# A change to a kernel

A Trainium2 kernel in raw Bass. Each change is traced through the code before it is run; then its result is given, and at the end why.

## The inputs

From the reference program:

~~~python
kernel_name = 'mk_conv_preact_d2_conv_nhwc512_r2_d96499'
~~~

The reference program's inputs, by name, type and shape:

~~~text
x: float32 [8, 48, 48, 256]
L0_conv_W_in: float32 [256, 1024]
L0_conv_conv_k: float32 [3, 3, 1, 512]
L0_conv_W_xproj: float32 [512, 40]
L0_conv_W_dt: float32 [8, 512]
L0_conv_b_dt: float32 [512]
L0_conv_A_log: float32 [16]
L0_conv_Dskip: float32 [512]
L0_conv_W_dtN: float32 [512, 16]
L0_conv_b_dtN: float32 [16]
L0_conv_ln_g: float32 [512]
L0_conv_ln_b: float32 [512]
L0_conv_W_out: float32 [512, 256]
L0_conv_b_out: float32 [256]
L1_conv_W: float32 [256, 256]
L1_conv_b: float32 [256]
~~~

## The kernel

This version passes the check below. Parts that the changes do not touch are left out, as marked.

~~~python
from contextlib import ExitStack
import concourse.bass as bass
from concourse import mybir
F32 = mybir.dt.float32
BF16 = mybir.dt.bfloat16
ALU = mybir.AluOpType
ACT = mybir.ActivationFunctionType
B, H, W, C = 8, 48, 48, 256
D, NS, RANK = 512, 16, 8
GROUP = 8
P = 128
CH, DC = C // P, D // P
ROWS = 8
T = ROWS * W
K = H // ROWS
NT = T // P
HW = H * W
HALO = (ROWS + 2) * W
# ... lines 19 to 26 stand in the diff
NHT = 4
# ... lines 28 to 69 stand in the diff
        out += {14: [(TIN, "gm0")], 15: [(TIN, "gv0")]}.get(s, [])
    return out
def does(b, k):
    if not isinstance(b, int):
        return {"main", PRE, POST, L1, TIN, GN1}
    kinds = set()
    if 0 <= b < B:
        kinds.add("main")
    if 0 <= b * K + k + 1 < B * K:
        kinds.add(PRE)
    if 0 <= b * K + k - 1 < B * K:
        kinds.add(POST)
    if 1 <= b <= B:
        kinds |= {L1, GN1}
    if -1 <= b < B - 1:
        kinds.add(TIN)
    return kinds
def bank_turns():
    turns, fills = {}, [0] * NWORK
    for b in range(-1, B + 1):
        for k in range(K):
            n = 0
# ... lines 92 to 100 stand in the diff
    back = 0
    while k < 0:
        k, back = k + K, back + 1
    if isinstance(b, int):
        return TURNS.get((b - back, k, name))
    known = {i: TURNS[i - back, k, name] for i in range(1, B - 1) if (i - back, k, name) in TURNS}
    bank, last = known[B - 2]
    growth = last - known[B - 3][1]
    assert all(known[i] == (bank, last - (B - 2 - i) * growth) for i in known)
    assert last - (B - 3) * growth >= 0
    return bank, b * growth + (last - (B - 2) * growth)
def vssm_lif_kernel(nc, x, w_in, conv_k, w_xproj, w_dt, b_dt, a_log, dskip, w_dtn, b_dtn, ln_g, ln_b,
                    w_out, b_out, w1, b1, out):
    ctx = ExitStack()
    with ctx:
        def sb(name, shape, dt=F32):
            return ctx.enter_context(nc.sbuf_tensor(name, shape, dt))
        def sem(name):
            return ctx.enter_context(nc.semaphore(name))
        ident = sb("ident", [P, P])
        group_mean = sb("group_mean", [P, P])
        win = sb("win", [P, CH, 2 * D])
        taps = sb("taps", [P, DC, TAPS])
# ... lines 124 to 126 left out
        wx = sb("wx", [P, DC, RANK + 2 * NS])
        wxp = sb("wxp", [P, DC, XP_ROWS])
# ... lines 129 to 132 left out
        bdt = sb("bdt", [P, DC])
        neg_a = sb("neg_a", [P, NS])
# ... lines 135 to 137 left out
        wo = sb("wo", [P, DC, C])
        bo = sb("bo", [P, CH])
# ... lines 140 to 145 left out
        img = sb("img", [P, 2, CH, HW])
# ... lines 147 to 150 left out
        xc = sb("xc", [P, 2, DC, T])
        dt = sb("dt", [P, 2, DC, T])
        xb = sb("xb", [P, DC, T])
        xp = sb("xp", [XP_ROWS, T])
        ct = sb("ct", [P, 2, NT * NS])
        bprod = sb("bprod", [XP_ROWS, T])
        bparts = sb("bparts", [XP_ROWS, 2, T], BF16)
        bbc = sb("bbc", [P, 3, T])
        decay = sb("decay", [P, 2, DC, T])
# ... lines 160 to 168 left out
        ln_rs = sb("ln_rs", [P, NT])
        ln_mr = sb("ln_mr", [P, NT])
        ln_nb = sb("ln_nb", [P, NT])
        gn_st = [sb(f"gn_st{w}", [P, CH, K * 6]) for w in range(2)]
# ... lines 173 to 181 left out
        work = ctx.enter_context(nc.psum_tensor("work", [P, NWORK, 512], F32))
        ht = ctx.enter_context(nc.psum_tensor("ht", [P, NHT, 512], F32))
        s_w = sem("weights_loaded")
        s_w1 = sem("w1_loaded")
        s_set_pool = sem("constants_by_pool")
        s_set_dve = sem("constants_by_dve")
        s_set_act = sem("constants_by_act")
        s_setp = sem("w1_transposed")
        filled = [sem(f"work_bank{i}_filled") for i in range(NWORK)]
        emptied = [sem(f"work_bank{i}_emptied") for i in range(NWORK)]
        s_xin = sem("x_tile_loaded")
        s_gst = [sem(f"gn{w}_stats") for w in range(2)]
        s_gag = [sem(f"gn{w}_channel_means") for w in range(2)]
        s_gdv = [sem(f"gn{w}_by_dve") for w in range(2)]
# ... lines 196 to 205 stand in the diff
        s_ht = sem("states_transposed")
        s_y = sem("y_accumulated")
        s_carry = sem("carry_saved")
        s_lnst = sem("ln_stats")
# ... lines 210 to 215 stand in the diff
        s_out = sem("out_tile_stored")
        s_edge = sem("xn_edge_zeroed")
        s_hold = {e: sem(f"{e}_wait_held") for e in ("pool", "act", "dve")}
        block = ctx.enter_context(nc.Block())
        def need(eng, s, value):
            if not isinstance(value, int) or value > 0:
                eng.wait_ge(s, value)
        def hold(name, eng, b):
            if not isinstance(b, int):
                eng.sem_inc(s_hold[name], 1)
        def await_filled(eng, b, k, name):
            at = turn(b, k, name)
            if at is not None:
                eng.wait_ge(filled[at[0]], at[1] + 1)
                return at[0]
        def await_emptied(eng, b, k, name):
            at = turn(b, k, name)
            if at is not None:
                eng.wait_ge(emptied[at[0]], at[1] + 1)
        def claim(pe, b, k, name):
            i, before = turn(b, k, name)
            need(pe, emptied[i], before)
            return i
        def img_par(b, d=0):
            return (b + d + 2) % 2
# ... lines 241 to 296 left out
        def _(pool):
# ... lines 298 to 321 left out
            for c in range(DC):
                g.tensor_scalar(skip_diag[:, c, :], ident[:, :], skip[:, c:c + 1], None, ALU.mult)
                for t in range(TAPS):
                    last = g.tensor_scalar(conv_diag[:, c, t, :], ident[:, :], taps[:, c, t:t + 1], None, ALU.mult)
            last.then_inc(s_set_pool, 1)
            def scale_input(w, e, b, k):
                await_emptied(pool, b, k, f"gv{w}")
                g.tensor_tensor(gn_rs[w][:, :], gn_ve[w][:, :], half_neg[:, 0:CH], ALU.pow).then_inc(s_gpl[w], 1)
                pool.wait_ge(s_gpl[w], e * 3 + 1)
                g.tensor_tensor(gn_mr[w][:, :], gn_mu[w][:, :], gn_rs[w][:, :], ALU.mult).then_inc(s_gpl[w], 1)
                pool.wait_ge(s_gpl[w], e * 3 + 2)
                hold("pool", pool, b)
                g.tensor_scalar(gn_nb[w][:, :], gn_mr[w][:, :], -1.0, 0.0, ALU.mult, ALU.add).then_inc(s_gpl[w], 1)
            def zero_edges(b, k):
                k1 = (k + 1) % K
                if k1 in (0, K - 1):
                    await_filled(pool, b, k - 1, f"z{DC - 1}")
                    hold("pool", pool, b)
                    edge = slice(0, W) if k1 == 0 else slice(HALO - W, HALO)
                    g.memset(xn[:, k1 % 3, :, edge], 0.0).then_inc(s_edge, 1)
            def scan_input(b, k, n, ahead):
                kq = (k + ahead) % K
# ... lines 344 to 350 stand in the diff
                                bbc[:, j, :].unsqueeze(1).to_broadcast([P, DC, T]),
# ... lines 352 to 377 stand in the diff
                p0 = (k - 1) % 2
                for s in range(NS):
                    if s == 0 and PRE in do:
                        zero_edges(b, k)
                    if s < NS - 1 and "main" in do:
                        scan_input(b, k, s + 1, 0)
                    if s == NS - 1 and PRE in do:
                        scan_input(b, k, 0, 1)
# ... lines 386 to 414 stand in the diff
                    if s == 3 and k == 1 and GN1 in do:
                        await_filled(pool, b, 1 - K, "b1")
                        pool.wait_ge(s_setp, 1)
                        await_filled(pool, b, 3 - K, "l5_1")
                        scale_input(1, b - 1, b, k)
                        pool.wait_ge(s_gpl[1], (b - 1) * 3 + 3)
                        hold("pool", pool, b)
                        for h in range(CH):
                            last = g.tensor_scalar(w1s[:, h, :], w1t[:, h, :], gn_rs[1][:, h:h + 1], 0.0,
                                                   ALU.mult, ALU.add)
                        last.then_inc(s_w1s, 1)
            walk(pool, iteration)
        @block.scalar
        def _(act):
# ... lines 429 to 432 left out
            a.activation(neg_a[:, :], a_raw[:, :], ACT.Exp).then_inc(s_set_act, 1)
            def iteration(b, k):
                do = does(b, k)
                q0, q1 = b * K + k - 1, b * K + k + 1
                k1 = (k + 1) % K
                p0, p1 = (k - 1) % 2, k1 % 2
                main, pre, post = "main" in do, PRE in do, POST in do
                def bank_copy(name, dst, cols, rows=P, view=lambda v: v, func=ACT.Copy, **kw):
                    i = await_filled(act, b, k, name)
# ... lines 442 to 447 stand in the diff
                        act.wait_ge(s_gpl[0], (b + d) * 3 + 3)
                        await_filled(act, b, k - 1, f"z{DC - 1}")
                        hold("act", act, b)
                        lo = k1 * T - W
                        r0, r1 = (W if k1 == 0 else 0), (HALO - W if k1 == K - 1 else HALO)
                        for h in range(CH):
# ... lines 454 to 470 stand in the diff
                            continue
                        if name[:2] == "bb":
                            n = int(name[2:])
                            i = (q1 if n < 2 else q1 - 1) * NS + n
# ... lines 475 to 480 stand in the diff
                                await_filled(act, b, k - 1, "cv3")
                            if c == 1:
                                await_filled(act, b, k - 1, "cv1")
                            if c == 2:
                                await_filled(act, b, k - 1, "cv2")
                            if c == 3:
# ... lines 487 to 505 stand in the diff
                            await_filled(act, b, k, f"bt{DC - 1}")
                            bank_copy(name, yg[:, c, :], T, func=ACT.Identity,
                                          bias=beta[:, c:c + 1], scale=gamma[:, c:c + 1])
                        elif name[0] == "z":
                            c = int(name[1:])
                            if c == 0:
                                if pre:
                                    act.wait_ge(s_dt, q1 + 1)
                                else:
                                    await_filled(act, b, k - 1, "wo1")
                            bank_copy(name, zs[:, c, :], T, func=ACT.Silu)
                            silu = True
                        elif name[:2] == "yi":
                            m = int(name[2:])
                            need(act, s_yz, (q1 - 1) * DC)
                            bank_copy(name, y[:, p1, m, :], D)
                        elif name[:2] == "ti":
                            kc, h = int(name[2]), int(name[4])
                            if not (isinstance(b, int) and b < 1):
                                act.wait_ge(s_lif, ((b - 1) * K + kc) * 6 + 6)
                            bank_copy(name, img[:, img_par(b, 1), h, kc * T:(kc + 1) * T], T)
                        elif name[:2] == "to":
                            kc, half = int(name[2]), int(name[4])
                            if half == 0:
                                act.wait_ge(s_out, ((b - 1) * K + kc) * 16 + 16)
                            dst = ot[:, 0:2, :] if half == 0 else ot[:, 2:3, :]
                            n = 2 if half == 0 else 1
# ... lines 533 to 550 stand in the diff
            v = nc.vector
            dve.wait_ge(s_w, N_W)
            dve.wait_ge(s_set_pool, 3)
            r1, r2, r3 = PART_ROW
            for r in PART_ROW:
# ... lines 556 to 561 stand in the diff
            dve.wait_ge(s_set_act, 1)
            dve.wait_ge(s_set_dve, 2)
            v.tensor_scalar(neg_a[:, :], neg_a[:, :], -1.0, None, ALU.mult).then_inc(s_set_dve, 1)
            def channel_means(w, e):
                dve.wait_ge(s_gst[w], (e + 1) * CH * K)
                hold("dve", dve, e)
                for h in range(CH):
                    v.bn_aggr(gn_mv[w][:, h, :], gn_st[w][:, h, :]).then_inc(s_gag[w], 1)
            def group_deviation(w, e, b, k):
                i = await_filled(dve, b, k, f"gm{w}")
                v.tensor_copy(gn_mu[w][:, :], work[:, i, 0:CH]).then_inc(emptied[i], 1)
                await_emptied(dve, b, k, f"gm{w}")
                v.tensor_tensor(gn_dm[w][:, :], gn_mv[w][:, :, 0], gn_mu[w][:, :], ALU.subtract).then_inc(s_gdv[w], 1)
                dve.wait_ge(s_gdv[w], e * 3 + 1)
                v.tensor_tensor(gn_sq[w][:, :], gn_dm[w][:, :], gn_dm[w][:, :], ALU.mult).then_inc(s_gdv[w], 1)
                dve.wait_ge(s_gdv[w], e * 3 + 2)
                v.tensor_tensor(gn_dv[w][:, :], gn_sq[w][:, :], gn_mv[w][:, :, 1], ALU.add).then_inc(s_gdv[w], 1)
            def group_variance(w, b, k):
                i = await_filled(dve, b, k, f"gv{w}")
                v.tensor_scalar(gn_ve[w][:, :], work[:, i, 0:CH], GN_EPS, None, ALU.add).then_inc(emptied[i], 1)
            def lif(b, k, kc):
                il = (b - 1) * K + kc
                par = img_par(b, -1)
                cols = slice(kc * T, (kc + 1) * T)
                if kc == 0:
                    await_emptied(dve, b, 1, "b1")
                await_filled(dve, b, {0: 3 - K, 1: 1, 2: 1, 3: 2, 4: 2, 5: 3}[kc], f"to{(kc - 1) % K}_1")
                for h in range(CH):
                    i = await_filled(dve, b, k, f"l{kc}_{h}")
                    v.scalar_tensor_tensor(out=ob[:, h, :], in0=work[:, i, 0:T], scalar=b1s[:, h:h + 1],
                                           in1=volt[:, h, cols], op0=ALU.add, op1=ALU.subtract).then_inc(emptied[i], 1)
                for h in range(CH):
                    await_emptied(dve, b, k, f"l{kc}_{h}")
                    v.scalar_tensor_tensor(out=volt[:, h, cols], in0=ob[:, h, :], scalar=0.5,
                                           in1=volt[:, h, cols], op0=ALU.mult, op1=ALU.add).then_inc(s_lif, 1)
# ... lines 597 to 603 left out
            def accumulate(b, k, n, before):
# ... lines 605 to 607 left out
                for m in range(NT):
# ... lines 609 to 616 left out
                    v.scalar_tensor_tensor(out=y[:, kq % 2, m, :], in0=ht[:, j, :],
                                           scalar=ct[:, kq % 2, m * NS + n:m * NS + n + 1],
                                           in1=y[:, kq % 2, m, :], op0=ALU.mult, op1=ALU.add).then_inc(s_y, 1)
            def iteration(b, k):
# ... lines 621 to 625 left out
                for s in range(NS):
                    i = (b * K + k) * NS + s
                    j = (k * NS + s) % 3
                    if main:
                        dve.wait_ge(s_dec, i + 1)
                        dve.wait_ge(s_u, i + 1)
                        if k > 0:
                            dve.wait_ge(s_carry, (b * (K - 1) + k - 1) * NS + s + 1)
                        for c in range(DC):
                            first = 0.0 if k == 0 else carry[:, c, s:s + 1]
                            last = v.tensor_tensor_scan(st[:, j, c, :], decay[:, s % 2, c, :], st[:, j, c, :],
                                                        first, ALU.mult, ALU.add)
                        last.then_inc(s_scan, 1)
                    if s > 0 and main:
                        accumulate(b, k, s - 1, 0)
                    if s == 0 and post:
                        accumulate(b, k, NS - 1, 1)
                    if main and k < K - 1:
                        dve.wait_ge(s_scan, i + 1)
                        v.tensor_copy(carry[:, :, s], st[:, j, :, T - 1]).then_inc(s_carry, 1)
                    if s == 0 and post:
                        for m in range(NT):
                            dve.wait_ge(s_y, (q0 * NS + NS - 1) * 3 + m + 1)
                            v.bn_stats(ln_st[:, m, :], y[:, p0, m, :]).then_inc(s_lnst, 1)
                        for m in range(NT):
                            dve.wait_ge(s_lnst, q0 * NT + m + 1)
                            hold("dve", dve, b)
# ... lines 653 to 686 stand in the diff
                            v.bn_stats(gn_st[0][:, h, kc * 6:kc * 6 + 6],
                                       img[:, img_par(b, 1), h, kc * T:(kc + 1) * T]).then_inc(s_gst[0], 1)
                    if k == 4 and TIN in do:
                        if s == 13:
                            channel_means(0, b + 1)
                        if s == 14:
                            group_deviation(0, b + 1, b, k)
                        if s == 15:
                            group_variance(0, b, k)
                    if k == 1 and GN1 in do:
# ... lines 697 to 702 left out
                    if k == 1 and s == 5 and GN1 in do:
                        jw = await_filled(dve, b, k, "b1")
                        v.tensor_tensor(b1s[:, :], work[:, jw, 0:CH], b1c[:, :], ALU.add).then_inc(emptied[jw], 1)
            walk(dve, iteration)
        @block.tensor
        def _(pe):
# ... lines 709 to 711 left out
            for hi in range(CH):
                for ho in range(CH):
                    last = t.transpose(ht[:, 0, hi * C + ho * P:hi * C + (ho + 1) * P],
                                       w1s[:, ho, hi * P:(hi + 1) * P], ident[:, :])
            last.then_inc(s_setp, 1)
            pe.wait_ge(s_set_dve, 2)
            pe.wait_ge(s_set_pool, 4)
            def conv(b, k, c, lo, hi):
                i = turn(b, k, f"cv{c}")[0]
                if lo == 0:
                    await_emptied(pe, b, k, f"xh{c}")
                    claim(pe, b, k, f"cv{c}")
                for tap in range(lo, hi):
                    dy, dx = divmod(tap, 3)
                    last = t.matmul(work[:, i, 0:T].rearrange("p (r w) -> p r w", w=W), conv_diag[:, c, tap, :],
                                    xhp[:, c % 3, dy:dy + ROWS, dx:dx + W], start=tap == 0, stop=tap == TAPS - 1)
                if hi == TAPS:
                    last.then_inc(filled[i], 1)
            def iteration(b, k):
                do = does(b, k)
                q0, q1 = b * K + k - 1, b * K + k + 1
                k1 = (k + 1) % K
                p0, p1 = (k - 1) % 2, k1 % 2
# ... lines 735 to 757 stand in the diff
                            c = int(name[2:])
                            pe.wait_ge(s_xn, q1 + 1)
                            if c == 0 and k1 == 0:
                                pe.wait_ge(s_edge, (b + 1) * 2 + 1)
                            if c == 0 and k1 == K - 1:
                                pe.wait_ge(s_edge, b * 2 + 2)
                            for h in range(CH):
                                last = t.matmul(work[:, i, 0:HALO], win[:, h, c * P:(c + 1) * P], xn[:, xn1, h, :],
                                                start=h == 0, stop=h == CH - 1)
                        elif name[0] == "z":
                            c = int(name[1:])
                            for h in range(CH):
                                last = t.matmul(work[:, i, 0:T], win[:, h, D + c * P:D + (c + 1) * P],
                                                xn[:, xn0, h, W:W + T], start=h == 0, stop=h == CH - 1)
                        elif name == "xp":
                            await_emptied(pe, b, k, f"cv{DC - 1}")
                            for c in range(DC):
# ... lines 775 to 784 stand in the diff
                            last = t.matmul(work[:, i, 0:T], wdt[:, c * P:(c + 1) * P], xp[:, :], start=True, stop=True)
                        elif name == "dn":
                            pe.wait_ge(s_dt, q1 + 1)
                            for c in range(DC):
                                last = t.matmul(work[0:XP_ROWS, i, 0:T], wnp[:, c, :], dt[:, p1, c, :],
# ... lines 790 to 796 stand in the diff
                        elif name[:2] == "wo":
                            h = int(name[2:])
                            for c in range(DC):
                                pe.wait_ge(s_yz, q0 * DC + c + 1)
                                last = t.matmul(work[:, i, 0:T], wo[:, c, h * P:(h + 1) * P], zs[:, c, :],
                                                start=c == 0, stop=c == DC - 1)
                        elif name[:2] == "yi":
                            m = int(name[2:])
                            for c in range(DC):
                                last = t.matmul(work[:, i, c * P:(c + 1) * P], xc[:, p1, c, m * P:(m + 1) * P],
                                                skip_diag[:, c, :], start=True, stop=True)
                        elif name[:2] == "ti":
                            kc, h = int(name[2]), int(name[4])
                            pe.wait_ge(s_xin, ((b + 1) * K + kc + 1) * 16)
                            for m in range(NT):
                                last = t.transpose(work[:, i, m * P:(m + 1) * P], xin[:, m, h * P:(h + 1) * P],
                                                   ident[:, :])
                        elif name[0] == "l":
                            kc, h = int(name[1]), int(name[3])
                            pe.wait_ge(s_w1s, b)
                            for hi in range(CH):
                                last = t.matmul(work[:, i, 0:T], w1s[:, hi, h * P:(h + 1) * P],
                                                img[:, img_par(b, -1), hi, kc * T:(kc + 1) * T],
                                                start=hi == 0, stop=hi == CH - 1)
                        elif name[:2] == "to":
                            kc, half = int(name[2]), int(name[4])
                            pe.wait_ge(s_lif, ((b - 1) * K + kc) * 6 + 4)
                            for m in ((0, 1) if half == 0 else (2,)):
                                for h in range(CH):
                                    o = (m - 2 * half) * C + h * P
                                    last = t.transpose(work[:, i, o:o + P], ob[:, h, m * P:(m + 1) * P],
                                                       ident[:, :])
                        elif name == "b1":
                            pe.wait_ge(s_gpl[1], (b - 1) * 3 + 3)
                            for ho in range(CH):
                                for hi in range(CH):
                                    last = t.matmul(work[:, i, ho:ho + 1], w1t[:, hi, ho * P:(ho + 1) * P],
                                                    gn_nb[1][:, hi:hi + 1], start=hi == 0, stop=hi == CH - 1)
                        elif name[:2] == "gm":
                            w = int(name[2])
                            e = b + 1 if w == 0 else b - 1
                            pe.wait_ge(s_gag[w], e * CH + CH)
                            last = t.matmul(work[:, i, 0:CH], group_mean[:, :], gn_mv[w][:, :, 0], start=True, stop=True)
                        elif name[:2] == "gv":
                            w = int(name[2])
                            e = b + 1 if w == 0 else b - 1
# ... lines 843 to 848 stand in the diff
                        pe.wait_ge(s_scan, i + 1)
                        for m in range(NT):
                            need(pe, s_y, 3 * i + m - NHT + 1)
                            for c in range(DC):
                                last = t.transpose(ht[:, (3 * s + m) % NHT, c * P:(c + 1) * P],
                                                   st[:, j, c, m * P:(m + 1) * P], ident[:, :])
                            last.then_inc(s_ht, 1)
            walk(pe, iteration)
# ... lines 857 to 860 left out
def kernel(**inputs):
# ... lines 862 to 867 left out
    for name in _INS:
        a = _np.ascontiguousarray(inputs[name])
        arrays[f"in_{name}_dram"] = a
        args.append(nc.dram_tensor(f"in_{name}_dram", a.shape, _mybir.dt.from_np(a.dtype), kind="ExternalInput").ap())
    for i, (shape, dtype) in enumerate(_OUTS):
        dt = _mybir.dt.from_np(_np.dtype(dtype))
        args.append(nc.dram_tensor(f"out_{i}_dram", shape, dt, kind="ExternalOutput").ap())
# ... lines 875 to 878 left out
~~~

## The check

Each version is built for the chip and then run in the instruction-level simulator with its race detector on. The run must end, and the outputs must be finite and agree with the reference within bounds. A version can fail by a data race, a semaphore race, a deadlock, NaN or inf, wrong values, a read of memory that it has not written, or a refusal by the build. The simulator fills memory that was never written with NaN and refuses most reads of bytes that still belong to an earlier tile.

## Change 1, to the kernel above

~~~diff
--- before.py
+++ after.py
@@ -19,8 +19,8 @@
 WP = W + 2
 TAPS = 9
 LN_EPS = GN_EPS = 1e-5
-EXP_CAP = float(2 ** 60)
 PART_ROW = (0, 64, 96)
+C_ROW = NS
 DT_ROW = 32
 XP_ROWS = PART_ROW[2] + NS
 NWORK = 4
@@ -28,42 +28,34 @@
 PRE, POST, L1, TIN, GN1 = "pre", "post", "l1", "tin", "gn1"
 L1_CHUNKS = {1: (0, 1), 2: (2, 3), 3: (4, 5)}
 TIN_CHUNKS = {2: (0, 1), 3: (2, 3), 4: (4, 5)}
-CONV_PARTS = {2: [(0, 0, 7)], 3: [(0, 7, 9), (1, 0, 5)], 4: [(1, 5, 9), (2, 0, 3)],
-              5: [(2, 3, 9), (3, 0, 1)], 6: [(3, 1, 9)]}
+CONV_PARTS = {0: [(0, 0, 1)], 1: [(0, 1, 4)], 2: [(0, 4, 9)], 3: [(1, 0, 3)], 4: [(1, 3, 9)],
+              5: [(2, 0, 6)], 6: [(2, 6, 9), (3, 0, 3)], 7: [(3, 3, 9)]}
+CONV_BANK = NWORK - 1
+AFTER_CONV = 8
 def groups(k, s):
     out = []
     if s < 14:
         out.append(("main", f"bb{s + 2}"))
-    if s == 0:
-        out += [(PRE, "xh0"), (PRE, "xh1")]
-    if s == 1:
-        out.append((PRE, "xh2"))
-    if s == 4:
-        out.append((PRE, "xh3"))
-    for d, lo, _ in CONV_PARTS.get(s, ()):
-        if lo == 0:
-            out.append((PRE, f"cv{d}"))
-    if s == 7:
-        out += [(PRE, "xp"), (PRE, "ct"), (PRE, "dt0"), (PRE, "dt1")]
-    if s == 8:
-        out += [(PRE, "dt2"), (PRE, "dt3")]
-    if s == 9:
-        out += [(POST, f"bt{d}") for d in range(DC)]
-    if s == 11:
-        out.append((PRE, "dn"))
-    if s == 12:
-        out += [(POST, f"z{d}") for d in range(DC)]
-    if s == 14:
-        out += [(POST, "wo0"), (POST, "wo1"), (PRE, "bb0")]
-    if s == 15:
-        out += [(PRE, "bb1"), (PRE, "yi0"), (PRE, "yi1"), (PRE, "yi2")]
+    out += {
+        0: [(PRE, "xh0"), (PRE, "xh1")],
+        1: [(PRE, "xh2")],
+        3: [(PRE, "xh3")],
+        8: [(PRE, "xp")],
+        9: [(PRE, "ct")] + [(PRE, f"dt{c}") for c in range(DC)],
+        10: [(POST, f"bt{c}") for c in range(DC)],
+        11: [(POST, f"z{c}") for c in range(DC)],
+        12: [(PRE, "dn")],
+        13: [(POST, "wo0")],
+        14: [(POST, "wo1"), (PRE, "bb0")],
+        15: [(PRE, "bb1"), (PRE, "yi0"), (PRE, "yi1"), (PRE, "yi2")],
+    }.get(s, [])
     if k in L1_CHUNKS:
         a, b = L1_CHUNKS[k]
         out += {8: [(L1, f"l{a}_0"), (L1, f"l{a}_1")], 10: [(L1, f"to{a}_0"), (L1, f"to{a}_1")],
-                11: [(L1, f"l{b}_0"), (L1, f"l{b}_1")], 13: [(L1, f"to{b}_0"), (L1, f"to{b}_1")]}.get(s, [])
+                13: [(L1, f"l{b}_0"), (L1, f"l{b}_1")], 15: [(L1, f"to{b}_0"), (L1, f"to{b}_1")]}.get(s, [])
     if k in TIN_CHUNKS:
         a, b = TIN_CHUNKS[k]
-        out += {6: [(TIN, f"ti{a}_0"), (TIN, f"ti{a}_1")], 12: [(TIN, f"ti{b}_0"), (TIN, f"ti{b}_1")]}.get(s, [])
+        out += {9: [(TIN, f"ti{a}_0"), (TIN, f"ti{a}_1")], 12: [(TIN, f"ti{b}_0"), (TIN, f"ti{b}_1")]}.get(s, [])
     if k == 1:
         out += {1: [(GN1, "gm1")], 2: [(GN1, "gv1")], 4: [(GN1, "b1")]}.get(s, [])
     if k == 4:
@@ -92,9 +84,14 @@
             for s in range(NS):
                 for kind, name in groups(k, s):
                     if kind in does(b, k):
-                        turns[b, k, name] = (n % NWORK, fills[n % NWORK])
-                        fills[n % NWORK] += 1
+                        i = n % (CONV_BANK if s < AFTER_CONV else NWORK)
+                        turns[b, k, name] = (i, fills[i])
+                        fills[i] += 1
                     n += 1
+                for c, lo, _ in CONV_PARTS.get(s, ()):
+                    if lo == 0 and PRE in does(b, k):
+                        turns[b, k, f"cv{c}"] = (CONV_BANK, fills[CONV_BANK])
+                        fills[CONV_BANK] += 1
     return turns
 TURNS = bank_turns()
 def turn(b, k, name):
@@ -196,10 +193,10 @@
         s_gpl = [sem(f"gn{w}_scale_and_shift") for w in range(2)]
         s_xn = sem("xn_ready")
         s_exp = sem("dt_exp")
-        s_cap = sem("dt_capped")
         s_ln = sem("dt_log")
         s_dt = sem("dt_ready")
-        s_split = sem("b_split")
+        s_cast = sem("b_part_cast")
+        s_rest = sem("b_rest_left")
         s_dec = sem("decay_ready")
         s_u = sem("scan_input_ready")
         s_scan = sem("scans_done")
@@ -210,6 +207,7 @@
         s_lnmv = sem("ln_mean_var")
         s_lnve = sem("ln_var_eps")
         s_lnp = sem("ln_by_pool")
+        s_yn = sem("y_normed")
         s_yz = sem("y_gated")
         s_w1s = sem("w1_scaled")
         s_lif = sem("lif_steps")
@@ -344,7 +342,12 @@
                 i = (b * K + k + ahead) * NS + n
                 j = (kq * NS + n) % 3
                 await_emptied(pool, b, k - 1 if n == 1 else k, f"bb{n}")
-                need(pool, s_y, 3 * (i - 2))
+                need(pool, s_ht, NT * (i - 2))
+                back = 3 - n if n < 3 else 0
+                kk = k + ahead - (1 if back else 0)
+                if kk % K < K - 1:
+                    images = b if kk >= 0 else b - 1
+                    need(pool, s_carry, (images * (K - 1) + kk) * NS + (n - 3) % NS + 1)
                 if n == 0:
                     await_emptied(pool, b, k, f"cv{DC - 1}")
                 g.tensor_tensor(st[:, j, :, :], xc[:, kq % 2, :, :],
@@ -352,26 +355,13 @@
                                 ALU.mult).then_inc(s_u, 1)
             def split(b, k):
                 q1 = b * K + k + 1
-                kq = (k + 1) % K
-                par = kq % 2
-                await_emptied(pool, b, k, "dn")
-                await_filled(pool, b, k - 1, f"bb{NS - 1}")
-                _, r2, r3 = PART_ROW
-                hold("pool", pool, b)
-                g.tensor_copy(bparts[:, par, :], bprod[:, :]).then_inc(s_split, 1)
-                pool.wait_ge(s_split, q1 * 5 + 1)
-                g.tensor_tensor(bprod[r2:XP_ROWS, :], bprod[r2:XP_ROWS, :], bparts[r2:XP_ROWS, par, :],
-                                ALU.subtract).then_inc(s_split, 1)
-                pool.wait_ge(s_split, q1 * 5 + 2)
-                hold("pool", pool, b)
-                g.tensor_copy(bparts[r2:XP_ROWS, par, :], bprod[r2:XP_ROWS, :]).then_inc(s_split, 1)
-                pool.wait_ge(s_split, q1 * 5 + 3)
-                g.tensor_tensor(bprod[r3:XP_ROWS, :], bprod[r3:XP_ROWS, :], bparts[r3:XP_ROWS, par, :],
-                                ALU.subtract).then_inc(s_split, 1)
-                pool.wait_ge(s_split, q1 * 5 + 4)
-                hold("pool", pool, b)
-                g.tensor_copy(bparts[r3:XP_ROWS, par, :], bprod[r3:XP_ROWS, :]).then_inc(s_split, 1)
-                pool.wait_ge(s_split, q1 * 5 + 5)
+                par = (k + 1) % 2
+                need(pool, s_u, q1 * NS - (1 if "main" in does(b, k) else 0))
+                for part, r0 in enumerate(PART_ROW[1:]):
+                    pool.wait_ge(s_cast, q1 * 3 + part + 1)
+                    g.tensor_tensor(bprod[r0:XP_ROWS, :], bprod[r0:XP_ROWS, :], bparts[r0:XP_ROWS, par, :],
+                                    ALU.subtract).then_inc(s_rest, 1)
+                    pool.wait_ge(s_rest, q1 * 2 + part + 1)
             def iteration(b, k):
                 do = does(b, k)
                 q0 = b * K + k - 1
@@ -386,29 +376,18 @@
                     if s == 1 and POST in do:
                         pool.wait_ge(s_lnve, q0 + 1)
                         g.tensor_tensor(ln_rs[:, :], ln_ve[:, :], half_neg[:, 0:NT], ALU.pow).then_inc(s_lnp, 1)
-                        pool.wait_ge(s_lnp, q0 * 6 + 1)
+                        pool.wait_ge(s_lnp, q0 * 3 + 1)
                         g.tensor_tensor(ln_mr[:, :], ln_mv[:, :, 0], ln_rs[:, :], ALU.mult).then_inc(s_lnp, 1)
-                        pool.wait_ge(s_lnp, q0 * 6 + 2)
+                        pool.wait_ge(s_lnp, q0 * 3 + 2)
                         hold("pool", pool, b)
                         g.tensor_scalar(ln_nb[:, :], ln_mr[:, :], -1.0, 0.0, ALU.mult, ALU.add).then_inc(s_lnp, 1)
-                    if s == 2 and POST in do:
-                        pool.wait_ge(s_lnp, q0 * 6 + 3)
-                        hold("pool", pool, b)
-                        for m in range(NT):
-                            g.tensor_scalar(y[:, p0, m, :], y[:, p0, m, :], ln_rs[:, m:m + 1], ln_nb[:, m:m + 1],
-                                            ALU.mult, ALU.add).then_inc(s_lnp, 1)
-                    if s == 9 and PRE in do:
-                        pool.wait_ge(s_exp, b * K + k + 2)
-                        dn = dt[:, (k + 1) % 2, :, :]
-                        hold("pool", pool, b)
-                        g.tensor_scalar(dn, dn, EXP_CAP, 0.0, ALU.min, ALU.max).then_inc(s_cap, 1)
-                    if s == 13 and POST in do:
+                    if s == 12 and POST in do:
                         yg = y[:, p0, :, :].rearrange("p m d -> p (m d)").rearrange("p (c t) -> p c t", c=DC)
                         for c in range(DC):
                             await_emptied(pool, b, k, f"z{c}")
                             await_emptied(pool, b, k, f"bt{c}")
                             g.tensor_tensor(zs[:, c, :], zs[:, c, :], yg[:, c, :], ALU.mult).then_inc(s_yz, 1)
-                    if s == 12 and PRE in do:
+                    if s == 13 and PRE in do:
                         split(b, k)
                     if s == 15 and k == 4 and TIN in do:
                         scale_input(0, b + 1, b, k)
@@ -442,6 +421,19 @@
                     if name[:2] == "ti":
                         hold("act", act, b)
                     a.activation(dst, view(work[0:rows, i, 0:cols]), func, **kw).then_inc(emptied[i], 1)
+                def next_decay():
+                    n = (s + 1) % NS
+                    if (main if s < NS - 1 else pre):
+                        ahead = 1 if s == NS - 1 else 0
+                        qn = b * K + k + ahead
+                        i = qn * NS + n
+                        need(act, s_scan, i - 1)
+                        if n == 0:
+                            act.wait_ge(s_dt, qn + 1)
+                            if isinstance(b, int) and b == -1:
+                                act.wait_ge(s_set_dve, 3)
+                        a.activation(decay[:, n % 2, :, :], dt[:, (k + ahead) % 2, :, :], ACT.Exp,
+                                     scale=neg_a[:, n:n + 1]).then_inc(s_dec, 1)
                 for s in range(NS):
                     if s == 0 and pre:
                         d = 1 if k == K - 1 else 0
@@ -454,17 +446,10 @@
                             last = a.activation(xn[:, k1 % 3, h, r0:r1], img[:, img_par(b, d), h, lo + r0:lo + r1],
                                                 ACT.Identity, bias=gn_nb[0][:, h:h + 1], scale=gn_rs[0][:, h:h + 1])
                         last.then_inc(s_xn, 1)
-                    if s == 9 and pre:
-                        await_emptied(act, b, k, f"dt{DC - 1}")
-                        a.activation(dt[:, p1, :, :], xb[:, :, :], ACT.Exp).then_inc(s_exp, 1)
-                    if s == 10 and pre:
-                        act.wait_ge(s_cap, q1 + 1)
-                        a.activation(dt[:, p1, :, :], dt[:, p1, :, :], ACT.Ln, bias=1.0).then_inc(s_ln, 1)
-                    for c, _, hi in CONV_PARTS.get(s, ()):
-                        if hi == TAPS and pre:
-                            if c == 0:
-                                need(act, s_u, (q1 - 1) * NS)
-                            bank_copy(f"cv{c}", xc[:, p1, c, :], T)
+                    if main and s < NS - 2:
+                        pass
+                    else:
+                        next_decay()
                     silu = False
                     for kind, name in groups(k, s):
                         if kind not in do:
@@ -475,6 +460,8 @@
                             need(act, s_u, i - 2)
                             kq = k1 if n < 2 else k
                             bank_copy(name, bbc[:, (kq * NS + n) % 3, :], T)
+                            if n > 1:
+                                next_decay()
                         elif name[:2] == "xh":
                             c = int(name[2:])
                             if c == 0:
@@ -487,19 +474,21 @@
                                 await_filled(act, b, k, "cv0")
                             bank_copy(name, xhp[:, c % 3, :, 1:1 + W], HALO,
                                           view=lambda v: v.rearrange("p (r w) -> p r w", w=W))
-                        elif name[:2] == "cv":
-                            continue
                         elif name == "xp":
                             await_emptied(act, b, k - 1, "dn")
                             bank_copy(name, xp[:, :], T, XP_ROWS)
                         elif name == "ct":
                             need(act, s_y, (q1 - 1) * NS * NT)
-                            bank_copy(name, ct[:, p1, :], NT * NS)
+                            bank_copy(name, ct[:, p1, :].rearrange("p (m n) -> p m n", m=NT), NT * XP_ROWS,
+                                      view=lambda v: v.rearrange("p (m r) -> p m r", m=NT)[:, :, C_ROW:C_ROW + NS])
                         elif name[:2] == "dt":
                             c = int(name[2:])
                             if c == 0:
                                 await_filled(act, b, k - 1, "wo1")
-                            bank_copy(name, xb[:, c, :], T, func=ACT.Identity, bias=bdt[:, c:c + 1])
+                            i = await_filled(act, b, k, name)
+                            a.activation(xb[:, c, :], work[:, i, 0:T], ACT.Identity, bias=bdt[:, c:c + 1])
+                            a.activation(dt[:, p1, c, :], work[:, i, 0:T], ACT.Abs,
+                                         bias=bdt[:, c:c + 1]).then_inc(emptied[i], 1)
                         elif name[:2] == "bt":
                             c = int(name[2:])
                             yg = y[:, p0, :, :].rearrange("p m d -> p (m d)").rearrange("p (c t) -> p c t", c=DC)
@@ -533,18 +522,30 @@
                             bank_copy(name, dst, n * C, view=lambda v, n=n: v.rearrange("p (m c) -> p m c", m=n))
                     if silu:
                         a.preload_act_table_set(TABLES)
-                    n = (s + 1) % NS
-                    if (main if s < NS - 1 else pre):
-                        ahead = 1 if s == NS - 1 else 0
-                        qn = b * K + k + ahead
-                        i = qn * NS + n
-                        need(act, s_scan, i - 1)
-                        if n == 0:
-                            act.wait_ge(s_dt, qn + 1)
-                            if isinstance(b, int) and b == -1:
-                                act.wait_ge(s_set_dve, 3)
-                        a.activation(decay[:, n % 2, :, :], dt[:, (k + ahead) % 2, :, :], ACT.Exp,
-                                     scale=neg_a[:, n:n + 1]).then_inc(s_dec, 1)
+                    for c, _, hi in CONV_PARTS.get(s, ()):
+                        if hi == TAPS and pre:
+                            if c == 0:
+                                need(act, s_u, (q1 - 1) * NS)
+                            bank_copy(f"cv{c}", xc[:, p1, c, :], T)
+                    if s == 2 and post:
+                        act.wait_ge(s_lnp, q0 * 3 + 3)
+                        for m in range(NT):
+                            a.activation(y[:, p0, m, :], y[:, p0, m, :], ACT.Identity, bias=ln_nb[:, m:m + 1],
+                                         scale=ln_rs[:, m:m + 1]).then_inc(s_yn, 1)
+                    if s == 9 and pre:
+                        await_emptied(act, b, k, f"dt{DC - 1}")
+                        a.activation(dt[:, p1, :, :], dt[:, p1, :, :], ACT.Exp, scale=-1.0).then_inc(s_exp, 1)
+                    if s == 10 and pre:
+                        act.wait_ge(s_exp, q1 + 1)
+                        a.activation(dt[:, p1, :, :], dt[:, p1, :, :], ACT.Ln, bias=1.0).then_inc(s_ln, 1)
+                    if s == 13 and pre:
+                        await_emptied(act, b, k, "dn")
+                        await_filled(act, b, k - 1, f"bb{NS - 1}")
+                        for part, row in enumerate(PART_ROW):
+                            if part > 0:
+                                act.wait_ge(s_rest, q1 * 2 + part)
+                            a.activation(bparts[row:XP_ROWS, p1, :], bprod[row:XP_ROWS, :],
+                                         ACT.Copy).then_inc(s_cast, 1)
             walk(act, iteration)
         @block.vector
         def _(dve):
@@ -556,6 +557,7 @@
                 v.tensor_copy(wxp[:, :, r:r + NS], wx[:, :, RANK:RANK + NS])
                 v.tensor_copy(wnp[:, :, r:r + NS], wn[:, :, :])
                 v.tensor_copy(one_hot[r:r + NS, :], ident[r:r + NS, r:r + NS])
+            v.tensor_copy(wxp[:, :, C_ROW:C_ROW + NS], wx[:, :, RANK + NS:RANK + 2 * NS])
             v.tensor_copy(wxp[:, :, DT_ROW:DT_ROW + RANK], wx[:, :, 0:RANK]).then_inc(s_set_dve, 1)
             dve.wait_ge(s_setp, 1)
             v.tensor_copy(w1t[:, :, :].rearrange("p h n -> p (h n)"), ht[:, 0, :]).then_inc(s_set_dve, 1)
@@ -653,34 +655,34 @@
                             v.bn_aggr(ln_mv[:, m, :], ln_st[:, m, :]).then_inc(s_lnmv, 1)
                         dve.wait_ge(s_lnmv, q0 * NT + NT)
                         v.tensor_scalar(ln_ve[:, :], ln_mv[:, :, 1], LN_EPS, None, ALU.add).then_inc(s_lnve, 1)
-                    if s == 11 and pre:
+                    if s == 10 and pre:
                         dve.wait_ge(s_ln, q1 + 1)
-                        v.tensor_tensor(dt[:, p1, :, :], dt[:, p1, :, :], xb[:, :, :], ALU.max).then_inc(s_dt, 1)
+                        v.scalar_tensor_tensor(out=dt[:, p1, :, :], in0=xb[:, :, :], scalar=0.0, in1=dt[:, p1, :, :],
+                                               op0=ALU.max, op1=ALU.add).then_inc(s_dt, 1)
                     if s == 12 and pre:
-                        need(dve, s_split, q1 * 5)
+                        need(dve, s_cast, q1 * 3)
                         jw = await_filled(dve, b, k, "dn")
                         v.scalar_tensor_tensor(out=bprod[:, :], in0=work[0:XP_ROWS, jw, 0:T], scalar=bn_rows[:, 0:1],
                                                in1=xp[:, :], op0=ALU.add, op1=ALU.mult).then_inc(emptied[jw], 1)
-                    if s == 15 and post:
-                        par = img_par(b, -1 if k == 0 else 0)
-                        kc = (k - 1) % K
-                        for h in range(CH):
-                            jw = await_filled(dve, b, k, f"wo{h}")
-                            xs = img[:, par, h, kc * T:(kc + 1) * T]
-                            v.scalar_tensor_tensor(out=xs, in0=work[:, jw, 0:T], scalar=bo[:, h:h + 1],
-                                                   in1=xs, op0=ALU.add, op1=ALU.add).then_inc(emptied[jw], 1)
-                        for h in range(CH):
-                            await_emptied(dve, b, k, f"wo{h}")
-                            hold("dve", dve, b)
-                            v.bn_stats(gn_st[1][:, h, kc * 6:kc * 6 + 6],
-                                       img[:, par, h, kc * T:(kc + 1) * T]).then_inc(s_gst[1], 1)
+                    if s in (13, 14) and post:
+                        h = s - 13
+                        jw = await_filled(dve, b, k, f"wo{h}")
+                        xs = img[:, img_par(b, -1 if k == 0 else 0), h, (k - 1) % K * T:((k - 1) % K + 1) * T]
+                        v.scalar_tensor_tensor(out=xs, in0=work[:, jw, 0:T], scalar=bo[:, h:h + 1],
+                                               in1=xs, op0=ALU.add, op1=ALU.add).then_inc(emptied[jw], 1)
+                    if s in (14, 15) and post:
+                        h, kc = s - 14, (k - 1) % K
+                        await_emptied(dve, b, k, f"wo{h}")
+                        hold("dve", dve, b)
+                        v.bn_stats(gn_st[1][:, h, kc * 6:kc * 6 + 6],
+                                   img[:, img_par(b, -1 if k == 0 else 0), h, kc * T:(kc + 1) * T]).then_inc(s_gst[1], 1)
                     if L1 in do and k in L1_CHUNKS:
-                        if s == 9:
+                        if s == 8:
                             lif(b, k, L1_CHUNKS[k][0])
-                        if s == 12:
+                        if s == 13:
                             lif(b, k, L1_CHUNKS[k][1])
-                    if TIN in do and k in TIN_CHUNKS and s in (7, 13):
-                        kc = TIN_CHUNKS[k][0 if s == 7 else 1]
+                    if TIN in do and k in TIN_CHUNKS and s in (11, 13):
+                        kc = TIN_CHUNKS[k][0 if s == 11 else 1]
                         for h in range(CH):
                             await_emptied(dve, b, k, f"ti{kc}_{h}")
                             hold("dve", dve, b)
@@ -735,23 +737,15 @@
                 main, pre = "main" in do, PRE in do
                 xn0, xn1 = (k - 1) % 3, k1 % 3
                 for s in range(NS):
-                    for c, lo, hi in CONV_PARTS.get(s, ()):
-                        if pre and lo > 0:
-                            conv(b, k, c, lo, hi)
                     for kind, name in groups(k, s):
                         if kind not in do:
-                            continue
-                        if name[:2] == "cv":
-                            for part in CONV_PARTS[s]:
-                                if part[0] == int(name[2]):
-                                    conv(b, k, *part)
                             continue
                         i = claim(pe, b, k, name)
                         if name[:2] == "bb":
                             n = int(name[2:])
                             par = p1 if n < 2 else k % 2
                             if n < 2:
-                                pe.wait_ge(s_split, q1 * 5 + 5)
+                                pe.wait_ge(s_cast, q1 * 3 + 3)
                             last = t.matmul(work[:, i, 0:T], one_hot[:, n:n + 1].to_broadcast([XP_ROWS, P]),
                                             bparts[:, par, :], start=True, stop=True)
                         elif name[:2] == "xh":
@@ -775,10 +769,10 @@
                                 last = t.matmul(work[0:XP_ROWS, i, 0:T], wxp[:, c, :], xc[:, p1, c, :],
                                                 start=c == 0, stop=c == DC - 1)
                         elif name == "ct":
+                            await_emptied(pe, b, k, "xp")
                             for m in range(NT):
-                                for c in range(DC):
-                                    last = t.matmul(work[:, i, m * NS:(m + 1) * NS], xc[:, p1, c, m * P:(m + 1) * P],
-                                                    wx[:, c, RANK + NS:RANK + 2 * NS], start=c == 0, stop=c == DC - 1)
+                                last = t.transpose(work[:, i, m * XP_ROWS:(m + 1) * XP_ROWS], xp[:, m * P:(m + 1) * P],
+                                                   ident[0:XP_ROWS, 0:XP_ROWS])
                         elif name[:2] == "dt":
                             c = int(name[2:])
                             await_emptied(pe, b, k, "xp")
@@ -790,7 +784,7 @@
                                                 start=c == 0, stop=c == DC - 1)
                         elif name[:2] == "bt":
                             c = int(name[2:])
-                            pe.wait_ge(s_lnp, q0 * 6 + 6)
+                            pe.wait_ge(s_yn, q0 * NT + NT)
                             for m in range(NT):
                                 last = t.transpose(work[:, i, m * P:(m + 1) * P], y[:, p0, m, c * P:(c + 1) * P],
                                                    ident[:, :])
@@ -843,6 +837,9 @@
                             pe.wait_ge(s_gdv[w], e * 3 + 3)
                             last = t.matmul(work[:, i, 0:CH], group_mean[:, :], gn_dv[w][:, :], start=True, stop=True)
                         last.then_inc(filled[i], 1)
+                    for part in CONV_PARTS.get(s, ()):
+                        if pre:
+                            conv(b, k, *part)
                     if main:
                         i = (b * K + k) * NS + s
                         j = (k * NS + s) % 3
~~~

### Trace

1. Hunks in order.
 - Constants: `EXP_CAP` goes. `C_ROW` = 16.
 - `CONV_PARTS`, `groups`: conv in s 0-7 on bank 3; l/to/ti/dt/bt/z/dn/wo move.
 - `bank_turns`: n%3 before s=8, n%4 from s=8, cv turns on bank 3.
 - Semaphores: `s_cap`, `s_split` out; `s_cast`, `s_rest`, `s_yn` in.
 - `scan_input`: `s_y` wait replaced by `s_ht` and `s_carry`.
 - `split`: casts move to ACT, subtractions stay on Pool.
 - Pool: y normalisation and cap removed; gating at s=12, split at s=13.
 - ACT: `next_decay`, ct view, Abs for dt, y normalisation, Exp/Ln, casts.
 - DVE: wxp columns, softplus sum, `s_cast`, wo, bn_stats, lif and ti steps.
 - PE: conv after the groups, ct as transposes of xp, new waits.

2. Banks. Do TURNS and PE claims agree in order? Both take the groups of an s first, then a conv part with lo == 0. Bank 3 gets cv0 (s0), cv1 (s3), cv2 (s5), cv3 (s6); groups with s<8 use 0-2. At s=6 PE runs (2,6,9), then cv3 claims bank 3, which needs cv2 emptied. ACT empties it at the end of its s=6, needing only bb8 (issued by PE before the conv) and scan 5. No cycle. The accumulation left open in bank 3 shares no bank with other groups' `start`.

3. Three banks at k=1: n=0..2 at s0; bb3, xh2, gm1 = 3,4,5; bb4, gv1 = 6,7; bb5, xh3 = 8,9; bb6, b1 = 10,11; bb7, bb8, bb9 = 12,13,14. bb9 takes b1's bank 2, emptied by DVE at s=5. bb5 needs gm1 emptied; gv1's own `s_gdv` wait already implies that. bb6 needs gv1 emptied by `group_variance`, whose step is in left-out lines; steps 2 to 4 of DVE all avoid needing PE s=4, so nothing printed forms a cycle.

4. s=10: ACT does not empty bt0 before `await_filled(... bt3)`. Order bb12, bt0..bt3: the four bt banks are distinct and bt3 reuses bb12's bank, which ACT empties first. s=13..15: bb15, wo0, l0, l1, wo1, bb0, bb1, yi0, yi1, yi2, to0, to1. bb0 reuses wo0 (DVE s13), bb1 and yi0 reuse l0 and l1 (DVE s13 lif), yi1 reuses wo1 (DVE s14). Consumers never need a later PE item.

5. Symbolic b: n restarts in each (b, k), so banks are constant, and all kinds are on for b = 1..6, so growth is constant. A k-1 lookup at k=0 uses image b-1, k=5, which has no L1 group; growth still matches the assert.

6. `scan_input`: st[j] was last used by state i-3. Readers are PE transposes, `s_ht` >= 3(i-2), and the carry copy. n=3, k=0, b=0: kk=0, value 0+0+1 = 1, right. n=1, k=2: kk=1, s'=14, value (b*5+1)*16+15, right. n=1, k=0: kk=-1, kk%6=5, skipped, and chunk 5 makes no carry copy. n=0 ahead at k=5: kk=5, skipped. The in-place scan is behind `s_ht` through `pe.wait_ge(s_scan, i + 1)`. The old `s_y` wait guarded only st; ct and y have their own waits.

7. `next_decay`: for s<14 it follows bb{s+2}; for s=14 and 15 it is at the top. At b=-1, k=5 only s=15 emits one. Slot n%2 was read by scan i-2, and `need(act, s_scan, i - 1)` covers it. dec14 is issued at ACT s=13 before the casts wait, so DVE can reach its later steps.

8. dt chain. Abs writes dt[p1] at s=9. Old readers: PE dn of iteration k-2, implied by the dn wait at xp, and ACT's own decays, whose scans were awaited. xb's old DVE reader is behind `act.wait_ge(s_dt, qn + 1)` at the previous s=15. Exp(-|x|), Ln(1+.), max(x,0)+. is softplus. The trio is ordered by dt3's emptied, `s_exp`, `s_ln`. The Trainium skill page on ScalarE activation LUTs lists abs as filler in every set, and PSUM reads by ScalarE are legal. z0's wait on `s_dt` needs DVE s=10, which needs ACT s=10: earlier in ACT order.

9. ct. wxp columns 16..31 receive `wx[:, :, RANK + NS:RANK + 2 * NS]`; they do not meet 0-15, 32-39, 64-79, 96-111. Transpose [112,128] to [128,112], three of them, 336 of 512 columns, identity 112x112. The view picks m and r 16..31 into m*16+n. PE waits emptied xp. Do C values in xp rows 16-31 leak into dt or B? wdt, wnp, bn_rows and one_hot clearing is in left-out lines. Those rows already entered the matmuls, so they had to hold finite values; zeros there are the natural reading, but the page does not print them. This remains a small residual risk.

10. Split. `s_cast` gets 3 per chunk, `s_rest` 2. ACT cast 0 waits dn emptied; Pool waits q1*3+1, subtracts rows 64:112; ACT waits q1*2+1, casts; Pool waits q1*3+2, subtracts 96:112; ACT waits q1*2+2, casts. Starts 0, 64, 96 are quadrant starts. bparts parity p1 was last read by bb15 of k-1, awaited. DVE rewrites bprod after `s_cast` >= q1*3, the last cast being after both subtractions. Pool's `s_u` wait is q1*16-1; n=14 is already issued in s=13, so it is met. At q1=0 it is skipped. bb0 waits q1*3+3.

11. y normalisation. `s_lnp` now rises 3 per chunk; ACT waits q0*3+3, and `s_yn` gives 3 per chunk with PE waiting q0*NT+NT. DVE's bn_stats reads are ordered through `s_lnst`, `s_lnve`, `s_lnp`. Pool's next write of ln_rs comes after it waited for z emptied, which is later in ACT's strict FIFO. yi overwrites the same parity after `s_yz` >= (q1-1)*4, i.e. this iteration's gating at Pool s=12.

12. xhp and xc. xh3 (slot 0) waits cv0 filled, PE s=2 against xh3 at s=3. cv0's copy waits `s_u` >= (q1-1)*16 before overwriting xc. xp waits cv3 emptied, ACT end of s=7.

13. DVE moves. wo0 at s13, wo1 at s14, stats at 14 and 15, each behind its emptied; channel means of k=1 come later. ti statistics at 11 and 13 follow ACT s=9 and 12; at k=4 they precede `channel_means` in s=13. lif a at s8 and b at s13 meet l at PE 8 and 13; lif b needs to_a filled at PE s=10. The ti and to order is unchanged for the left-out sync stream.

14. Weighing. No fault is found in banks, counts or ranges. The riskiest new access is Pool's early overwrite of st, closed by `need(pool, s_ht, NT * (i - 2))` with the `s_carry` wait. Residual doubt lies in unprinted clearing of helper rows and hidden DVE steps. The forecast is a pass.

Verdict before the run: it passes the check (chance of passing: 83 in 100).

### Result

The version passed the check.

## Why change 1 passed

A near version failed with a data race:

~~~text
RaceCondition: Serialization hazard (Pool instruction with Q7 core 4 reading SBUF partitions 64-79 then Pool instruction with Q7 core 0 reading SBUF partitions 64-79): the earlier instruction is Pool instruction #79 and engine Pool is only synchronized with Pool instructions through #77 when the current instruction issues; two Q7 cores both reading, or both writing, the same 16 SBUF partitions at the same time can corrupt data and hang the Pool engine (seen on trn2 hardware). Make the Pool engine wait for the earlier instruction's completion before it issues the current one.
Earlier instruction:
[cut]
~~~

From that version to this one:

~~~diff
--- before.py
+++ after.py
@@ -357,8 +357,10 @@
                 q1 = b * K + k + 1
                 par = (k + 1) % 2
+                need(pool, s_u, q1 * NS - (1 if "main" in does(b, k) else 0))
                 for part, r0 in enumerate(PART_ROW[1:]):
                     pool.wait_ge(s_cast, q1 * 3 + part + 1)
                     g.tensor_tensor(bprod[r0:XP_ROWS, :], bprod[r0:XP_ROWS, :], bparts[r0:XP_ROWS, par, :],
                                     ALU.subtract).then_inc(s_rest, 1)
+                    pool.wait_ge(s_rest, q1 * 2 + part + 1)
             def iteration(b, k):
                 do = does(b, k)
~~~

The likeliest break is on Pool, in `split`. Its subtractions start at partition 64 and then 96, while `scan_input` and the gating start at 0. Counted from the operand's start, core 4 of a full instruction and core 0 of the first subtraction both read partitions 64-79. The message states the rule: Pool must wait for the earlier instruction's completion before issuing such a pair. The Trainium skill's GPSIMD page adds that consecutive Pool instructions are not a barrier between cores.

The near version's `split` had no wait that covers Pool's own immediately preceding work, and the message reports exactly core 4 then core 0 on 64-79. The earlier instruction is likely the `scan_input` multiply for n=14. Here `need(pool, s_u, q1 * NS - (1 if "main" in does(b, k) else 0))` closes it: that multiply brings `s_u` to (q1-1)*16+15 = q1*16-1. With q1=0 no scan input precedes the split and the wait is skipped.

The other added line, `pool.wait_ge(s_rest, q1 * 2 + part + 1)`, also orders the final subtraction before the next full Pool instruction. Between the two subtractions, the `s_cast` wait already orders them through ACT's `s_rest` wait. Removing either line alone was not run.

On a chip. No chip run of this version is shown, and a pass in the simulator leaves that open.

The trace in hindsight. The forecast was right. The trace only partly reached the deciding point: step 10 computed the `s_u` value q1*16-1 and noted that it is met, but treated it as a deadlock question and never compared Q7 cores with start partitions. Step 14 named the `st` overwrite as the riskiest access, which steps 6 and 14 close correctly with `s_ht` and `s_carry`. Steps 3 and 9 rested partly on left-out lines (`group_variance`'s place, helper-row clearing); the pass settles both doubts for the simulator.

To carry over. When a Pool instruction starting at partition 64 or 96 stands beside one starting at 0, map both operands to Q7 cores from their own starts and require a completion wait, before and after, wherever different cores touch the same 16 partitions.
